# A change to a kernel

A Trainium2 kernel in raw Bass. Each change is traced through the code before it is run; then its result is given, and at the end why.

## The inputs

From the reference program:

~~~python
kernel_name = 'mk_prb_d4_jaxref_r8_b8c64a'
~~~

The reference program's inputs, by name, type and shape:

~~~text
L0_attn_x: float32 [16, 256, 128]
L0_attn_norm_weight: float32 [128]
L0_attn_Wk: float32 [64, 128]
L0_attn_Wv: float32 [128, 128]
L0_attn_Wq: float32 [64, 128]
L0_attn_eta: float32 [64]
L0_attn_Wout: float32 [128, 128]
L0_ffn_W1: float32 [512, 128]
L0_ffn_b1: float32 [512]
L0_ffn_W2: float32 [128, 512]
L0_ffn_b2: float32 [128]
L1_attn_norm_g: float32 [128]
L1_attn_norm_b: float32 [128]
L1_attn_qw: float32 [128, 128]
L1_attn_kw: float32 [128, 128]
L1_attn_vw: float32 [128, 128]
L1_attn_ow: float32 [128, 128]
L1_attn_ob: float32 [128]
L1_attn_ffn_norm_g: float32 [128]
L1_attn_ffn_norm_b: float32 [128]
L1_attn_w1: float32 [256, 128]
L1_attn_b1: float32 [256]
L1_attn_w2: float32 [128, 256]
L1_attn_b2: float32 [128]
L1_ffn_gate_w: float32 [128, 4]
L1_ffn_gate_b: float32 [4]
L1_ffn_dp_w1: float32 [128, 64]
L1_ffn_dp_b1: float32 [64]
L1_ffn_dp_w2: float32 [64, 1]
L1_ffn_dp_b2: float32 [1]
L1_ffn_ew1: float32 [4, 128, 256]
L1_ffn_eb1: float32 [4, 256]
L1_ffn_ew2: float32 [4, 256, 128]
L1_ffn_eb2: float32 [4, 128]
L2_attn_mem_W: float32 [128, 128]
L2_attn_mem_b: float32 [128]
L2_attn_P: float32 [10, 128]
L2_attn_Wi: float32 [128, 128]
L2_attn_bi: float32 [128]
L2_attn_Wl1: float32 [128, 128]
L2_attn_bl1: float32 [128]
L2_attn_Wl2: float32 [128, 128]
L2_attn_bl2: float32 [128]
L2_attn_Wo: float32 [128, 128]
L2_attn_bo: float32 [128]
L2_attn_fgate: float32 [1]
L2_attn_lrate: float32 [1]
L2_attn_Wg: float32 [128, 256]
L2_attn_bg: float32 [128]
L2_attn_W1: float32 [512, 128]
L2_attn_b1: float32 [512]
L2_attn_W2: float32 [128, 512]
L2_attn_b2: float32 [128]
L2_attn_g1: float32 [128]
L2_attn_be1: float32 [128]
L2_attn_g2: float32 [128]
L2_attn_be2: float32 [128]
L2_attn_g3: float32 [128]
L2_attn_be3: float32 [128]
L2_ffn_gate: float32 [128, 8]
L2_ffn_W1: float32 [8, 128, 512]
L2_ffn_b1: float32 [8, 512]
L2_ffn_W2: float32 [8, 512, 128]
L2_ffn_b2: float32 [8, 128]
L2_ffn_Ws1: float32 [128, 512]
L2_ffn_bs1: float32 [512]
L2_ffn_Ws2: float32 [512, 128]
L2_ffn_bs2: float32 [128]
L3_attn_w_qkv: float32 [384, 128]
L3_attn_b_qkv: float32 [384]
L3_attn_w_out: float32 [128, 128]
L3_attn_b_out: float32 [128]
L3_ffn_w1: float32 [8, 128, 512]
L3_ffn_b1: float32 [8, 512]
L3_ffn_w2: float32 [8, 512, 128]
L3_ffn_b2: float32 [8, 128]
L3_ffn_gate_w: float32 [128, 8]
L3_ffn_gate_b: float32 [8]
~~~

## The kernel

This version passes the check below. Parts that the changes do not touch are left out, as marked.

~~~python
from contextlib import ExitStack
import numpy as np
import concourse.bass as bass
from concourse import mybir
ALU = mybir.AluOpType
ACT = mybir.ActivationFunctionType
F32 = mybir.dt.float32
I32 = mybir.dt.int32
BF16 = mybir.dt.bfloat16
AX = mybir.AxisListType.X
T = 4096
NB, S = 16, 256
TW = 512
NT = T // TW
C = 8
NC = S // C
EARLY = [
    ("wk", 128), ("wq", 128), ("wv", 128), ("wout", 128), ("f1", 512), ("f2", 512),
    ("q1", 128), ("k1", 128), ("v1", 128), ("o1", 128), ("w11", 256), ("w12", 256),
    ("gw1", 4), ("dw1", 64), ("dw2", 1),
]
WEIGHTS = [
# ... lines 23 to 26 left out
BIASES = [
# ... lines 28 to 35 left out
CONSTS = [
# ... lines 37 to 41 left out
ECONSTS = [("sel", 1024), ("dq", 256), ("dk", 256)]
def offsets(table):
    at, n = {}, 0
    for name, w in table:
        at[name] = (n, w)
        n += w
    return at, n
WAT, NW = offsets(WEIGHTS)
EAT, NE = offsets(EARLY + ECONSTS)
BAT, NBI = offsets(BIASES)
CAT, NCO = offsets(CONSTS)
def constants():
# ... lines 54 to 82 left out
    c["desc"] = np.tile(8.0 - np.arange(8), (128, 1))
    c["par"] = (p[:, None] // 64 == (p[None, :] // C) % 2)
    c["i40"] = np.tile(np.arange(40)[None, :], (128, 1))
    c["pcol"] = p[:, None]
    c["colr"] = np.tile(np.concatenate([(p // 8) % 4 == r for r in range(4)])[None, :], (128, 1))
    c["colr"] = np.tile(c["colr"], 1)
    return {n: np.asarray(a, np.float32) for n, a in c.items()}
class Eng:
    def __init__(self, sem):
        self.sem, self.n, self.items = sem, 0, []
    def __call__(self, fn, *waits):
        self.items.append((fn, flat(waits), True))
        self.n += 1
        return (self.sem, self.n)
    def chain(self, fn, *waits):
        return self(fn, (self.sem, self.n), *waits)
    def last(self):
        return (self.sem, self.n)
    def dma(self, fn, tok, *waits):
        self.items.append((lambda e: fn(e).then_inc(tok[0], 16), flat(waits), False))
    def play(self, eng):
        seen = {}
        for fn, waits, counted in self.items:
            for sem, v in waits:
                if v > seen.get(id(sem), 0):
                    eng.wait_ge(sem, v)
                    seen[id(sem)] = v
            r = fn(eng)
            if counted:
                r.then_inc(self.sem, 1)
def flat(waits):
    out = []
    for w in waits:
        if isinstance(w, list):
            out += flat(w)
        elif w is not None:
            out.append(w)
    return out
class Ring:
    def __init__(self, ids):
        self.idle = [(k, []) for k in ids]
        self.n = len(self.idle)
    def get(self):
        return self.idle.pop(0)
    def free(self, k, *toks):
        self.idle.append((k, list(toks)))
    def reset(self):
        assert len(self.idle) == self.n
        self.idle = [(k, []) for k, _ in sorted(self.idle)]
def pipe(gens, depth):
    gens = iter(gens)
    live = []
    while True:
        if len(live) < depth:
            g = next(gens, None)
            if g is not None:
                live.append(g)
        if not live:
            return
        for g in list(live):
            if next(g, 1) is not None:
                live.remove(g)
def program(nc, xT, early, wts, bia, con, m1, m2, m3, outT):
    with ExitStack() as ctx:
        def sb(name, shape, dt=F32):
            return ctx.enter_context(nc.sbuf_tensor(name, shape, dt))
        def sem(name):
            return ctx.enter_context(nc.semaphore(name))
        A, V, G, P, SP = (Eng(sem("s_" + n)) for n in ("act", "dve", "pool", "pe", "sp"))
        BIG = [sb(f"big{i}", [128, T]) for i in range(8)]
        WT = sb("wt", [128, NW])
        BI = sb("bi", [128, NBI])
        CO = sb("co", [128, NCO])
        MW = sb("mw", [128, 8192])
        TMP = sb("tmp", [128, 9, TW])
        SM = sb("sm", [128, 1100])
        PS = ctx.enter_context(nc.psum_tensor("ps", [128, 8, 512], F32))
        def W(n, a=0, b=None):
            if n in EAT:
                o, w = EAT[n]
                return MW[:, 2048 + o + a:2048 + o + (w if b is None else b)]
            o, w = WAT[n]
            return WT[:, o + a:o + (w if b is None else b)]
        def B(n, a=0, b=None):
            o, w = BAT[n]
            return BI[:, o + a:o + (w if b is None else b)]
        def K(n, a=0, b=None):
            if n in EAT:
                return W(n, a, b)
            o, w = CAT[n]
            return CO[:, o + a:o + (w if b is None else b)]
        smat = [0]
        def small(n):
            a = smat[0]
            smat[0] += n
            assert smat[0] <= 1100
            return SM[:, a:a + n]
        PB = Ring(range(8))
        TB = Ring(range(9))
        RST = small(32)
        RR = Ring(range(8))
        def mm(out, lhsT, rhs, start=True, stop=True):
            return lambda e: e.matmul(out, lhsT, rhs, start=start, stop=stop)
        def mms(*fs):
            def go(e):
                for f in fs:
                    r = f(e)
                return r
            return go
        def act(out, in_, f, scale=1.0, bias=None, **kw):
            if f == ACT.Copy:
                return lambda e: e.activation(out, in_, f, scale=scale, **kw)
            return lambda e: e.activation(out, in_, f, bias=K("zero")[0:out.shape[0], :] if bias is None else bias,
                                          scale=scale, **kw)
        def tt(out, a, b, op):
            return lambda e: e.tensor_tensor(out, a, b, op)
        def ts(out, a, s1, s2, op0, op1=None):
            if op1 is None:
                return lambda e: e.tensor_scalar(out, a, s1, None, op0)
            return lambda e: e.tensor_scalar(out, a, s1, s2, op0, op1)
        def stt(out, a, s, b, op0, op1):
            return lambda e: e.scalar_tensor_tensor(out=out, in0=a, scalar=s, in1=b, op0=op0, op1=op1)
        def ttr(out, a, b, acc):
            return lambda e: e.tensor_tensor_reduce(out, a, b, 1.0, 0.0, ALU.mult, ALU.add, acc)
        def red(out, a, op=ALU.add):
            return lambda e: e.tensor_reduce(out, a, AX, op)
        def rcp(out, a):
            return lambda e: e.reciprocal(out, a)
        def tr(out, a):
            n = a.shape[0]
            return lambda e: e.transpose(out, a, K("ident")[0:n, 0:n])
        def cp(out, a):
            return lambda e: e.tensor_copy(out, a)
        MU, AD, SU, MX, MN = ALU.mult, ALU.add, ALU.subtract, ALU.max, ALU.min
        def bar():
            toks = [e.last() for e in (A, V, G, P)]
            for e in (A, V, G, P):
                e.items.append((lambda eng: None, toks, False))
            for r in (PB, TB, RR):
                r.reset()
            return toks
        def sl(t):
            return slice(t * TW, (t + 1) * TW)
        s_x, s_w, s_c, s_m1, s_m2, s_m3 = (sem(n) for n in ("d_x", "d_w", "d_c", "d_m1", "d_m2", "d_m3"))
        X = BIG[1]
# ... lines 228 to 235 left out
        def rstd_gen(sq, k, eps, mean, res, floor=None, n=TW):
# ... lines 237 to 254 left out
            res.append((b, p))
        def ln_gen(src, dst, t, eps=None, gb=None, rms=False, wait=()):
            s = sl(t)
            if not rms:
                b, w = PB.get()
                p = P(mm(PS[:, b, :], K("mean"), src[:, s]), w, *wait)
                yield
                v = V(tt(dst[:, s], src[:, s], PS[:, b, :], SU), p)
# ... lines 263 to 279 left out
            if gb is not None and len(gb) == 2:
                yield
                A(act(dst[:, s], dst[:, s], ACT.Identity, bias=gb[1]), v)
        def lin_gen(t, dst, w, src, f, bias=None, scale=1.0):
            b, wt = PB.get()
            p = P(mm(PS[:, b, :], w, src[:, sl(t)]), wt)
            yield
            a = A(act(dst[:, sl(t)], PS[:, b, :], f, bias=bias, scale=scale), p)
            PB.free(b, a)
        def ffn_gen(t, src, w1, b1, nh, func, w2, fin):
            bo, wo = PB.get()
            hs = []
# ... lines 292 to 310 left out
        pipe((ln_gen(X, XN, t) for t in range(NT)), 4)
        bar()
        pipe((ln_gen(XN, XR, t, eps=K("eps6"), gb=[B("nw")], rms=True) for t in range(NT)), 4)
# ... lines 314 to 332 left out
        pipe([g for t in range(NT) for g in (phi_gen(t, KB, W("wk"), EK), phi_gen(t, Q, W("wq")),
                                              lin_gen(t, VT, W("wv"), XR, ACT.Copy))], 4)
        qs = small(8)
# ... lines 336 to 346 left out
        RND = 12582912.0
# ... lines 348 to 354 left out
        def fin0(t):
            def f(b, p):
                V(stt(X[:, sl(t)], PS[:, b, :], B("f2b"), X[:, sl(t)], AD, AD), p)
                return V.chain(tt(X[:, sl(t)], X[:, sl(t)], XN[:, sl(t)], AD))
            return f
        pipe((ffn_gen(t, XN, lambda j: W("f1", 128 * j, 128 * j + 128), lambda j: B("f1b", j, j + 1), 4, ACT.Relu,
                      lambda j: W("f2", 128 * j, 128 * j + 128), fin0(t)) for t in range(NT)), 2)
        bar()
        def cv(buf, c, r=slice(0, 128)):
            return buf[r, 128 * c:128 * c + 128]
        U = BIG[7]
        Mst = U[:, 0:1024].rearrange("p (a d) -> p a d", a=8)
        Mun = U[:, 1024:2048].rearrange("p (a d) -> p a d", a=8)
        EKBL = U[:, 2048:3072].rearrange("p (a h f) -> p a h f", a=8, h=2)
        RT = [U[:, 3072:3776].rearrange("p (j x) -> p j x", j=8), TMP[:, 0:2, :].rearrange("p a n -> p (a n)")[:, 0:704]
              .rearrange("p (j x) -> p j x", j=8)]
        EXP = TMP[:, 2:4, :].rearrange("p a n -> p (a n)")[:, 0:704].rearrange("p (j x) -> p j x", j=8)
# ... lines 372 to 377 left out
        SC = [TMP[:, 6 + i, :] for i in range(2)]
# ... lines 379 to 381 left out
        KEM = [XN[:, 256 * i:256 * i + 256].rearrange("p (k n) -> p k n", k=2) for i in range(2)]
        def sv(i):
            o = SC[i]
            return dict(ek=o[:, 0:64], kap=o[:, 64:65], eb=o[:, 65:66], vs=o[:, 66:67], c=o[:, 67:68],
                        G=o[:, 68:92], e1=o[:, 92:172], rep=o[:, 172:252], B=o[:, 252:260], F=o[:, 260:268],
                        x=o[:, 268:356], t8=o[:, 356:364], kapn=o[:, 364:365], nB=o[:, 365:373],
                        K3=o[:, 373:400], C2=o[:, 400:424], d8=o[:, 424:432], u8=o[:, 432:440])
        st = small(64)
# ... lines 390 to 412 left out
        def outer(a, n, b, m):
            return (a.rearrange("p (x y) -> p x y", y=1).broadcast_to((128, n, m)),
                    b.rearrange("p (x y) -> p x y", x=1).broadcast_to((128, n, m)))
# ... lines 416 to 518 left out
        for _ in prep(0):
# ... lines 520 to 522 left out
        P_, q_ = Pst, qst
# ... lines 524 to 662 left out
        pipe((mo_gen(b_) for b_ in range(NB)), 4)
        bar()
        X = BIG[0]
        XG, XA, QF, KF, YF = BIG[2], BIG[3], BIG[4], BIG[5], BIG[6]
        XN = BIG[1]
        pipe((ln_gen(X, XN, t) for t in range(NT)), 4)
# ... lines 669 to 673 left out
        gsc = small(32)
        def group_norm(src, dst, g_, b_):
            for n in range(NB):
                V.chain(lambda e, n=n: e.bn_stats(bst, src[:, n * S:(n + 1) * S]))
# ... lines 678 to 715 left out
        pipe([g for t in range(NT) for g in (qk_gen(t, W("q1"), QF, "dq"), qk_gen(t, W("k1"), KF, "dk"))], 3)
        bar()
        AB = BIG[7]
        KM = [AB[:, 1024 * i:1024 * i + 1024].rearrange("p (r n) -> p r n", r=4) for i in range(2)]
        VM = [AB[:, 2048 + 1024 * i:3072 + 1024 * i].rearrange("p (a r n) -> p a r n", a=2, r=4) for i in range(2)]
        KT_ = [BIG[6][:, 256 * i:256 * i + 256].rearrange("p (a n) -> p a n", a=2) for i in range(2)]
        VTK = [BIG[6][:, 512 + 256 * i:768 + 256 * i].rearrange("p (a n) -> p a n", a=2) for i in range(2)]
        SBD = [BIG[6][:, 1024 + 128 * i:1152 + 128 * i] for i in range(2)]
        YT = [BIG[6][:, 1280 + 256 * i:1536 + 256 * i] for i in range(2)]
        S1 = [BIG[6][:, 1792 + 1024 * i:2816 + 1024 * i].rearrange("p (a r n) -> p a r n", a=2, r=4) for i in range(2)]
        setfree = [[], []]
# ... lines 727 to 789 left out
        pipe((ret_gen(n) for n in range(NB)), 2)
        bar()
        group_norm(XA, XG, B("fg1"), B("fb1"))
        def fin1(t):
            def f(b, p):
                v = V(stt(X[:, sl(t)], PS[:, b, :], B("b12"), X[:, sl(t)], AD, AD), p)
                return V.chain(tt(X[:, sl(t)], X[:, sl(t)], XA[:, sl(t)], AD))
            return f
# ... lines 798 to 800 left out
        R = [BIG[7][:, 256 * i:256 * i + 256] for i in range(8)]
        def r3(ap, n):
            return ap[:, 0:32 * n].rearrange("p (b e) -> p b e", e=n)
        def bc(ap, n):
            return ap.rearrange("p (b e) -> p b e", e=1).broadcast_to((128, 32, n))
        def logits(wt, n, bias, dst):
            p = P(mms(*[mm(PS[:, 0, n * k:n * k + n], XN[:, 128 * k:128 * k + 128], wt) for k in range(32)]))
            if bias is None:
                V.chain(cp(dst[:, 0:32 * n], PS[:, 0, 0:32 * n]), p)
            else:
                V.chain(tt(r3(dst, n), r3(PS[:, 0, :], n),
                           bias.rearrange("p (b e) -> p b e", b=1).broadcast_to((128, 32, n)), AD), p)
        def softmax8(lg, n, tmp):
            m, z = small(32), small(32)
            V.chain(red(m, r3(lg, n), MX))
            V.chain(tt(r3(lg, n), r3(lg, n), bc(m, n), SU))
            a = A(act(lg[:, 0:32 * n], lg[:, 0:32 * n], ACT.Exp), V.last())
            V.chain(red(z, r3(lg, n)), a)
            V.chain(rcp(z, z))
            V.chain(tt(r3(lg, n), r3(lg, n), bc(z, n), MU))
        def moe(n, nh, w1, b1, func, w2, b2, wtok, waits):
            def gen(t, e_):
                b, w = PB.get()
# ... lines 824 to 829 left out
                PB.free(b, a0)
                def fin(bo, p):
                    v = V(stt(TMP[:, kb, :], PS[:, bo, :], b2(e_), TMP[:, kb, :], AD, MU), p, a0)
                    v2 = V.chain(tt(X[:, sl(t)], X[:, sl(t)], TMP[:, kb, :], AD))
                    TB.free(kb, v2)
                    return v
# ... lines 836 to 890 left out
        pipe((ln_gen(X, XN, t) for t in range(NT)), 4)
# ... lines 892 to 894 left out
        def xt_gen(k, dst):
            b, w = PB.get()
            p = P(mms(*[tr(PS[:, b, 128 * j:128 * j + 128], XN[:, 128 * (k + j):128 * (k + j) + 128])
                        for j in range(4)]), w)
            yield
            a = A(act(dst[:, 128 * k:128 * k + 512], PS[:, b, :], ACT.Copy), p)
            PB.free(b, a)
        pipe((xt_gen(4 * k, XT) for k in range(8)), 2)
        bar()
        d_idx = nc.dram_tensor("d_idx", (4096,), mybir.dt.uint32).ap()
        d_xt = nc.dram_tensor("d_xt", (4096, 136), F32).ap()
        d_acc = nc.dram_tensor("d_acc", (4096, 128), F32).ap()
        d_xs = nc.dram_tensor("d_xs", (5120, 128), F32).ap()
        d_ys = nc.dram_tensor("d_ys", (5120, 128), F32).ap()
# ... lines 909 to 913 left out
        IX = small(32).bitcast(mybir.dt.uint32)
        def views(a, n, b, m):
            return (a[:, 0:n].rearrange("p (x y) -> p x y", y=1).broadcast_to((128, n, m)),
                    b.rearrange("p (x y) -> p x y", x=1).broadcast_to((128, n, m)))
# ... lines 918 to 922 left out
        V.chain(lambda e: e.memset(thr, 0.0))
        def b32(ap):
            return ap.rearrange("p (b e) -> p b e", b=1).broadcast_to((128, 32, 8))
        for bit in range(29, -1, -1):
# ... lines 927 to 934 left out
        def prefix(m, out, tmp):
            p = P(mms(mm(PS[:, 0, 0:256], K("lt"), m), mm(PS[:, 0, 256:512], K("one"), m)), V.last())
            V.chain(cp(tmp, PS[:, 0, 256:512]), p)
            x, y = tmp, out
            for sh in (1, 2, 4, 8, 16):
                V.chain(cp(y[:, 0:8 * sh], x[:, 0:8 * sh]))
                V.chain(tt(y[:, 8 * sh:256], x[:, 8 * sh:256], x[:, 0:256 - 8 * sh], AD))
                x, y = y, x
            V.chain(tt(x, x, PS[:, 0, 256:512], SU))
            V.chain(tt(out, x, PS[:, 0, 0:256], AD))
# ... lines 945 to 961 left out
        OH = BIG[4][:, :].bitcast(BF16).rearrange("p (x n) -> p x n", n=32)
        OL = BIG[5][:, :].bitcast(BF16).rearrange("p (x v n) -> p x v n", v=2, n=16)
        V.chain(tt(OH, *views(ph, 256, K("i40", 0, 32), 32), ALU.is_equal))
        LO = BIG[6][:, 0:2048].bitcast(BF16).rearrange("p (x n) -> p x n", n=16)
# ... lines 966 to 975 left out
        IDX = BIG[6][:, 2048:2048 + 32].bitcast(mybir.dt.uint32).rearrange("p (h l) -> p h l", h=2)
# ... lines 977 to 1006 left out
        def gx(e_):
            return BIG[3][:, 544 * e_:544 * e_ + 544] if e_ < 7 else BIG[7][:, 0:544]
        def experts2():
            YO = [BIG[5][:, 512 * i:512 * i + 512] for i in range(8)]
            def gen(e_):
# ... lines 1012 to 1035 left out
                kk, aa = hs[3]
                p = P(mm(PS[:, bo, :], MW[:, 4096 + 512 * e_ + 384:4096 + 512 * e_ + 512], TMP[:, kk, :],
                         start=False, stop=True), aa)
                TB.free(kk, p)
                yield
                k, w = TB.get()
                a = A(act(TMP[:, k, :], PS[:, bo, :], ACT.Identity, bias=B("m2b2", e_, e_ + 1)), p, w)
                yield
                p = P(mms(*[tr(PS[:, bo, 128 * q:128 * q + 128], TMP[:, k, 128 * q:128 * q + 128]) for q in range(4)]), a)
                TB.free(k, p)
                yield
                for q in range(4):
                    v = V(ts(YO[e_][:, 128 * q:128 * q + 128], PS[:, bo, 128 * q:128 * q + 128],
                             gx(e_)[:, 136 * q + 128 + e_:136 * q + 129 + e_], None, MU), p)
                PB.free(bo, v)
                before = (s_s[e_ - 1], 64) if e_ else (s_z, 64)
                for q in range(4):
                    c = 4 * e_ + q
                    src = YO[e_][:, 128 * q:128 * q + 128]
                    G.dma(lambda e, src=src, c=c: e.indirect_dma_start(
                        d_acc, bass.IndirectOffsetOnAxis(ap=IX[:, c:c + 1], axis=0), src, None, compute_op=AD),
                        (s_s[e_], 0), v, before)
            pipe((gen(e_) for e_ in range(8)), 2)
            s_a = sem("d_a")
            SP.dma(lambda e: e.dma_start(BIG[6][:, :].rearrange("p (b d) -> p b d", b=32),
                                         d_acc.rearrange("(b p) d -> p b d", p=128)), (s_a, 16), (s_s[7], 64), bar())
            for k in range(8):
                b, w = PB.get()
                p = P(mms(*[tr(PS[:, b, 128 * q:128 * q + 128], BIG[6][:, 512 * k + 128 * q:512 * k + 128 * q + 128])
                            for q in range(4)]), w, (s_a, 16))
                v = V(tt(X[:, 512 * k:512 * k + 512], X[:, 512 * k:512 * k + 512], PS[:, b, :], AD), p)
                PB.free(b, v)
        XP = DG[0:32, 0:2048].rearrange("p (b d) -> p b d", b=16)
        for q_ in range(4):
            b, w = PB.get()
            p = P(mms(*[tr(PS[0:32, b, 128 * j:128 * j + 128],
                           XN[:, 256 * (4 * q_ + j) + 96:256 * (4 * q_ + j) + 128]) for j in range(4)]), w)
            a = A(act(XP[:, 4 * q_:4 * q_ + 4, :], PS[0:32, b, :].rearrange("p (b d) -> p b d", b=4), ACT.Copy), p)
            PB.free(b, a)
        bar()
        wm, wz = small(32), small(32)
        SCL = 128 ** -0.5
        def win_gen(k):
            half = k % 2
            nk = 160 if half else 128
            q0 = 128 * k
            b, w = PB.get()
            p = P(mm(PS[:, b, 0:nk], XN[:, q0:q0 + 128], XN[:, q0 + 128 - nk:q0 + 128]), w)
            yield
            kt, w = TB.get()
            sc_ = TMP[:, kt, 0:nk]
            v = V(stt(sc_, PS[:, b, 0:nk], SCL, K("band") if half else K("band0"), MU, AD), p, w)
            PB.free(b, v)
            v = V.chain(red(wm[:, k:k + 1], sc_, MX))
            v = V.chain(ts(wm[:, k:k + 1], wm[:, k:k + 1], -1.0, None, MU))
            yield
            a = A(act(sc_, sc_, ACT.Exp, bias=wm[:, k:k + 1], accum_out=wz[:, k:k + 1]), v)
            yield
            v = V(rcp(wz[:, k:k + 1], wz[:, k:k + 1]), a)
            v = V.chain(ts(sc_, sc_, wz[:, k:k + 1], None, MU))
            yield
            b, w = PB.get()
            fs = [tr(PS[:, b, 0:128], sc_[:, nk - 128:nk])]
            if half:
                fs.append(tr(PS[0:32, b, 128:256], sc_[:, 0:32]))
            p = P(mms(*fs), v, w)
            yield
            a = A(act(TMP[:, kt, 256:384], PS[:, b, 0:128], ACT.Copy), p)
            if half:
                a = A(act(TMP[0:32, kt, 384:512], PS[0:32, b, 128:256], ACT.Copy), p)
            yield
            fs = [mm(PS[:, b, 256:384], XT3[:, k, :], TMP[:, kt, 256:384], stop=not half)]
            if half:
                fs.append(mm(PS[:, b, 256:384], XP[:, k // 2, :], TMP[0:32, kt, 384:512], start=False))
            p = P(mms(*fs), a)
            TB.free(kt, p)
            yield
            v = V(tt(X1[:, q0:q0 + 128], PS[:, b, 256:384], XN[:, q0:q0 + 128], AD), p)
            PB.free(b, v)
        pipe((win_gen(k) for k in range(32)), 4)
        bar()
        pipe((ln_gen(X1, X1, t, gb=[B("g21"), B("be21")]) for t in range(NT)), 4)
        bar()
        def kn_gen(src, dst, n0, n):
            k, w = TB.get()
            a = A(act(TMP[:, k, 0:n], src[:, n0:n0 + n], ACT.Square), w)
            yield
            res = []
            yield from rstd_gen(a, k, None, False, res, 1e-12, n)
            b, p = res[0]
            v = V(tt(dst[:, n0:n0 + n], src[:, n0:n0 + n], PS[:, b, 0:n], MU), p)
            PB.free(b, v)
        pk = small(50)
# ... lines 1129 to 1131 left out
        bim = small(1)
        V(tt(bim, B("memb"), B("bi"), SU))
        bar()
        DF = DG
        def mem_gen(kn, kp, h1, h2, df, n0, n):
            s = slice(n0, n0 + n)
            b, w = PB.get()
            p = P(mm(PS[:, b, 0:n], W("wi"), kn[:, s]), w)
            yield
            k, w = TB.get()
            a = A(act(TMP[:, k, 0:n], PS[:, b, 0:n], ACT.Identity, bias=B("bi")), p, w)
            PB.free(b, a)
            yield
            b, w = PB.get()
            p = P(mm(PS[:, b, 0:n], W("wl1"), TMP[:, k, 0:n]), a, w)
            yield
            k2, w = TB.get()
            a = A(act(TMP[:, k2, 0:n], PS[:, b, 0:n], ACT.Silu, bias=B("bl1")), p, w)
            PB.free(b, a)
            yield
            b, w = PB.get()
            p = P(mm(PS[:, b, 0:n], W("wl2"), TMP[:, k2, 0:n]), a, w)
            TB.free(k2, p)
            yield
            a = A(act(h2[:, s], PS[:, b, 0:n], ACT.Silu, bias=B("bl2")), p)
            PB.free(b, a)
            yield
            b, w = PB.get()
            p = P(mm(PS[:, b, 0:n], W("memT"), h2[:, s]), a, w)
            yield
            v = V(stt(df[:, s], PS[:, b, 0:n], B("memb"), TMP[:, k, 0:n], AD, SU), p)
            PB.free(b, v)
            TB.free(k, v)
# ... lines 1165 to 1169 left out
        PB = Ring(range(7))
        def gr_gen(k, n, h2, df):
            s = slice(128 * k, 128 * k + n)
            b, w = PB.get()
            p = P(mms(tr(PS[0:n, b, 0:128], h2[:, s]),
                      tr(PS[0:n, b, 128:256], df[:, s])), w)
            yield
            kt, w = TB.get()
            a = A(act(TMP[0:n, kt, 0:256], PS[0:n, b, 0:256], ACT.Copy), p, w)
            PB.free(b, a)
            yield
            last = n != 128
            p = P(mm(PS[:, 7, 0:128], TMP[0:n, kt, 0:128], TMP[0:n, kt, 128:256], start=(k == 0 and not last), stop=last), a)
            TB.free(kt, p)
        pipe([gr_gen(k, 128, H2, DF) for k in range(32)] + [gr_gen(0, 10, ph2, pdf)], 3)
        wnew = TMP[:, 8, 0:128]
# ... lines 1186 to 1192 left out
        PB = Ring(range(8))
        TB = Ring(range(8))
        MO = KN
        def mo2_gen(t):
# ... lines 1197 to 1200 left out
            k, w = TB.get()
            a = A(act(TMP[:, k, :], PS[:, b, :], ACT.Identity, bias=B("memb")), p, w)
            PB.free(b, a)
            yield
            b, w = PB.get()
            p = P(mm(PS[:, b, :], W("wo2"), TMP[:, k, :]), a, w)
            yield
            a = A(act(MO[:, s], PS[:, b, :], ACT.Identity, bias=B("bo2")), p)
            PB.free(b, a)
            yield
# ... lines 1211 to 1213 left out
            yield
            a = A(act(TMP[:, k, :], PS[:, b, :], ACT.Sigmoid, bias=B("bg")), p)
            PB.free(b, a)
            yield
            v = V(tt(DG[:, s], X1[:, s], MO[:, s], SU), a)
            v = V.chain(tt(DG[:, s], DG[:, s], TMP[:, k, :], MU))
            TB.free(k, v)
# ... lines 1221 to 1223 left out
        pipe((mo2_gen(t) for t in range(NT)), 3)
        bar()
        TB = Ring(range(9))
        X2 = DG
        pipe((ln_gen(DG, X2, t, gb=[B("g22"), B("be22")]) for t in range(NT)), 4)
        bar()
        def fin2(t):
            def f(b, p):
                return V(stt(H1[:, sl(t)], PS[:, b, :], B("b22"), X2[:, sl(t)], AD, AD), p)
            return f
# ... lines 1234 to 1236 left out
        pipe((ln_gen(H1, H1, t, gb=[B("g23"), B("be23")]) for t in range(NT)), 4)
        bar()
        fetch2()
        def fin2s(t):
            def f(b, p):
                v = V(stt(X[:, sl(t)], PS[:, b, :], B("bs2"), X[:, sl(t)], AD, AD), p)
                return V.chain(tt(X[:, sl(t)], X[:, sl(t)], H1[:, sl(t)], AD))
            return f
# ... lines 1245 to 1248 left out
        mw_free = bar()
        SP.dma(lambda e: e.dma_start(MW[:, :], m3), (s_m3, 16), mw_free, (s_m2, 16))
        pipe((ln_gen(X, XN, t) for t in range(NT)), 4)
        bar()
        XU = BIG[5]
# ... lines 1254 to 1259 left out
        p3 = r3(R[0], 8)
        V.chain(red(m, p3, MX))
        V.chain(tt(p3, p3, bc(m, 8), ALU.is_equal))
        V.chain(tt(p3, p3, K("desc").rearrange("p (b e) -> p b e", b=1).broadcast_to((128, 32, 8)), MU))
        V.chain(red(m, p3, MX))
        V.chain(tt(p3, p3, bc(m, 8), ALU.is_equal))
        SCR = BIG[7][:, 3072:4096]
# ... lines 1267 to 1269 left out
        EXI, IXP = SCR[:, 600:640].bitcast(I32), IX
        V.chain(red(cnt, R[0].rearrange("p (b e) -> p e b", e=8)))
        p = P(mm(PS[:, 1, 0:8], K("one"), cnt), V.last())
        V.chain(ts(e1, PS[:, 1, 0:8], 127.0, None, AD), p)
        V.chain(cp(nt.bitcast(I32), e1))
        V.chain(ts(e1.bitcast(I32), nt.bitcast(I32), 7, None, ALU.arith_shift_right))
        V.chain(cp(nt, e1.bitcast(I32)))
        V.chain(cp(e1, nt))
        x, y = e1, e2
        for sh in (1, 2, 4):
            V.chain(cp(y[:, 0:sh], x[:, 0:sh]))
            V.chain(tt(y[:, sh:8], x[:, sh:8], x[:, 0:8 - sh], AD))
            x, y = y, x
        pre, tot = R[1], R[2]
        prefix(R[0], pre, tot)
        V.chain(tt(y, x, nt, SU))
        V.chain(ts(y, y, 128.0, None, MU))
        V.chain(tt(r3(pre, 8), r3(pre, 8), b32(y), AD))
        V.chain(tt(pre, pre, R[0], MU))
        V.chain(red(m, r3(pre, 8)))
        vix = V.chain(cp(IXP, m))
        for k in range(32):
            G.dma(lambda e, k=k: e.indirect_dma_start(
                d_xs, bass.IndirectOffsetOnAxis(ap=IXP[:, k:k + 1], axis=0), XU3[:, k, :], None),
                (s_sx, 0), vix, A.last(), (s_zx, 80))
        V.chain(tt(oh, *views(K("i40"), 40, x, 8), ALU.is_ge))
        V.chain(red(expf, oh))
        V.chain(ts(expf, expf, 7.0, None, MN))
        V.chain(cp(EXI, expf))
        V.chain(tt(oh, *views(expf, 40, K("i40", 0, 8), 8), ALU.is_equal))
        V.chain(ts(ohT, expf, K("pcol"), None, ALU.is_equal))
        pr4 = TMP[:, 0:3, :].rearrange("p a n -> p (a n)")[:, 0:1280].rearrange("p (i j e) -> p i j e", j=4, e=8)
        V.chain(tt(pr4, oh.rearrange("p i (j e) -> p i j e", j=1).broadcast_to((128, 40, 4, 8)),
                   B("m3b1").rearrange("p (i e j) -> p i j e", i=1, e=8).broadcast_to((128, 40, 4, 8)), MU))
        V.chain(red(b1t, pr4))
        bar()
        XSA, XSB = BIG[6], BIG[7][:, 2048:3072]
        xs3 = d_xs.rearrange("(i p) d -> p i d", p=128)
        ys3 = d_ys.rearrange("(i p) d -> p i d", p=128)
        def tile(i):
            return XSA[:, 128 * i:128 * i + 128] if i < 32 else XSB[:, 128 * (i - 32):128 * (i - 31)]
        for g_ in range(5):
            sbv = (XSA[:, 1024 * g_:1024 * g_ + 1024] if g_ < 4 else XSB).rearrange("p (i d) -> p i d", i=8)
            SP.dma(lambda e, g_=g_, sbv=sbv: e.dma_start(sbv, xs3[:, 8 * g_:8 * g_ + 8, :]), (s_lx[g_], 16), (s_sx, 512))
        QF, KF, VF, CF = BIG[2], BIG[3], BIG[4], BIG[5]
        pipe([g for t in range(NT) for g in (lin_gen(t, QF, W("qkv", 0, 128), XN, ACT.Identity, bias=B("bqkv", 0, 1)),
                                              lin_gen(t, KF, W("qkv", 128, 256), XN, ACT.Identity, bias=B("bqkv", 1, 2)))], 4)
        VF3 = VF[:, :].rearrange("p (b d) -> p b d", b=32)
        def v3_gen(k):
            b, w = PB.get()
            p = P(mms(*[mm(PS[:, b, 128 * j:128 * j + 128], XN[:, 128 * (k + j):128 * (k + j) + 128], W("qkv", 256, 384))
                        for j in range(4)]), w)
            yield
            v = V(tt(VF3[:, k:k + 4, :], PS[:, b, :].rearrange("p (b d) -> p b d", b=4),
                     B("bv3").rearrange("p (b d) -> p b d", b=1).broadcast_to((128, 4, 128)), AD), p)
            PB.free(b, v)
        pipe((v3_gen(4 * k) for k in range(8)), 2)
        bar()
        def e3_gen(i):
            b, w = PB.get()
            p = P(tr(PS[:, b, 0:128], tile(i)), w, (s_lx[i // 8], 16), (s_m3, 16))
            yield
            k, w = TB.get()
            a = A(act(TMP[:, k, 0:128], PS[:, b, 0:128], ACT.Copy), p, w)
            yield
            def first(e, k=k, b=b):
                x = e.value_load(EXI[0:1, i:i + 1], min_val=0, max_val=7)
                return e.matmul(PS[:, b, :], TMP[:, k, 0:128], MW[:, bass.ds(x * 512, 512)], start=True, stop=True)
            p = P(first, a)
            TB.free(k, p)
            yield
            k, w = TB.get()
            v = V(cp(TMP[:, k, :], PS[:, b, :]), p, w)
            yield
            p = P(mms(*[tr(PS[:, b, 128 * j:128 * j + 128], TMP[:, k, 128 * j:128 * j + 128]) for j in range(4)]), v)
            yield
            for j in range(4):
                if j % 4 == 3:
                    v = V(ts(TMP[:, k, 384:512], PS[:, b, 384:512], b1t[:, i, 3:4], 0.0, AD, MX), p, a)
                else:
                    a = A(act(TMP[:, k, 128 * j:128 * j + 128], PS[:, b, 128 * j:128 * j + 128], ACT.Relu,
                              bias=b1t[:, i, j:j + 1]), p)
            PB.free(b, a, v)
            yield
            b, w = PB.get()
            def second(e, k=k, b=b):
                x = e.value_load(EXI[0:1, i:i + 1], min_val=0, max_val=7)
                e.matmul(PS[:, b, 0:128], ohT[:, i:i + 1].broadcast_to((128, 128)), W("b2r"), start=True, stop=False)
                for j in range(4):
                    r = e.matmul(PS[:, b, 0:128], TMP[:, k, 128 * j:128 * j + 128],
                                 MW[:, bass.ds(x * 512 + (4096 + 128 * j), 128)], start=False, stop=(j == 3))
                return r
            p = P(second, a, v, w)
            TB.free(k, p)
            yield
            v = V(cp(tile(i), PS[:, b, 0:128]), p)
            PB.free(b, v)
            if i % 8 == 7:
                g_ = i // 8
                sbv = (XSA[:, 1024 * g_:1024 * g_ + 1024] if g_ < 4 else XSB).rearrange("p (i d) -> p i d", i=8)
                SP.dma(lambda e: e.dma_start(ys3[:, 8 * g_:8 * g_ + 8, :], sbv), (s_wy, 16 * g_ + 16), v)
        pipe((e3_gen(i) for i in range(40)), 4)
        for e_ in (A, V, G, P):
            e_.items.append((lambda eng: None, [(s_wy, 80)], False))
        bar()
        YG = BIG[1][:, :].rearrange("p (b d) -> p b d", b=32)
        def y3_gather(k):
            G.dma(lambda e: e.indirect_dma_start(
                YG[:, k, :], None, d_ys, bass.IndirectOffsetOnAxis(ap=IXP[:, k:k + 1], axis=0)), (s_gy, 0), (s_wy, 80))
        EN = CF
        esum = small(8)
        def en_gen(t):
            k, w = TB.get()
            a = A(act(TMP[:, k, :], QF[:, sl(t)], ACT.Square), w)
            yield
            b, w = PB.get()
            p = P(mm(PS[:, b, :], K("s8"), TMP[:, k, :]), a, w)
            TB.free(k, p)
            yield
            a = A(act(EN[:, sl(t)], PS[:, b, :], ACT.Sqrt, accum_out=esum[:, t:t + 1]), p)
            PB.free(b, a)
        pipe((en_gen(t) for t in range(NT)), 3)
        bar()
        et = small(2)
        V(red(et[:, 0:1], esum))
        p = P(mm(PS[:, 0, 0:1], K("one"), et[:, 0:1]), V.last())
        V(ts(et[:, 1:2], PS[:, 0, 0:1], 0.1 / (128.0 * T), None, MU), p)
        V.chain(ts(EN[:, :], EN[:, :], et[:, 1:2], None, ALU.is_gt))
        V.chain(tt(KF[:, :], KF[:, :], EN[:, :], MU))
        bar()
        ISQ = float(np.float32(1.0) / np.sqrt(np.float32(8.0)))
        QM = [BIG[6][:, 1024 * i:1024 * i + 1024].rearrange("p (r n) -> p r n", r=4) for i in range(2)]
        VM = [BIG[6][:, 2048 + 1024 * i:3072 + 1024 * i].rearrange("p (a r n) -> p a r n", a=2, r=4) for i in range(2)]
        PP = [BIG[7][:, 512 * i:512 * i + 512].rearrange("p (a n) -> p a n", a=2) for i in range(8)]
        PTT = [BIG[5][:, 512 * i:512 * i + 512].rearrange("p (a n) -> p a n", a=2) for i in range(8)]
        prg = Ring(range(8))
        ptr = Ring(range(8))
        mxr = Ring(range(8))
        mx = small(16)
        ZZ = [small(32) for _ in range(2)]
        setfree = [[], []]
        con_ = {}
        def at_gen(n, h_):
            i = n % 2
            c0 = n * S
            g_, r = h_ // 4, h_ % 4
            r32 = slice(32 * g_, 32 * g_ + 32)
            if h_ == 0:
                w0 = setfree[i]
                vq = [V(ts(QM[i][:, q, :], QF[:, c0:c0 + S], K("rm", q, q + 1), None, MU), w0) for q in range(4)]
                gv = [G(tt(VM[i][:, h], VF3[:, 2 * n + h, :].rearrange("p (r n) -> p r n", r=1).broadcast_to((128, 4, 128)),
                           K("colr").rearrange("p (r n) -> p r n", r=4), MU), w0) for h in range(2)]
                y3_gather(2 * n)
                y3_gather(2 * n + 1)
                con_[n] = (vq, gv, w0) + PB.get()
            vq, gv, w0, bo, wo = con_[n]
            b, w = PB.get()
            p = P(mms(*[mm(PS[:, b, 256 * h:256 * h + 256], QM[i][r32, r, 128 * h:128 * h + 128],
                           KF[r32, c0:c0 + S]) for h in range(2)]), vq, w)
            yield
            m_, wm_ = mxr.get()
            mm_ = mx[:, 2 * m_:2 * m_ + 2]
            v = V(red(mm_, PS[:, b, :].rearrange("p (h n) -> p h n", h=2), MX), p, wm_)
            v = V.chain(ts(mm_, mm_, -ISQ, None, MU))
            yield
            kp, wp = prg.get()
            for h in range(2):
                a = A(act(PP[kp][:, h, :], PS[:, b, 256 * h:256 * h + 256], ACT.Exp, scale=ISQ,
                          bias=mm_[:, h:h + 1], accum_out=ZZ[i][:, 16 * h + h_:16 * h + h_ + 1]), v, wp, w0)
            mxr.free(m_, a)
            PB.free(b, a)
            yield
            b, w = PB.get()
            p = P(mms(*[tr(PS[:, b, 256 * jh + 128 * ih:256 * jh + 128 * ih + 128],
                           PP[kp][:, ih, 128 * jh:128 * jh + 128]) for jh in range(2) for ih in range(2)]), a, w)
            prg.free(kp, p)
            yield
            kt, wt = ptr.get()
            f = PTT[kt]
            if r % 2:
                a2 = A(act(f, PS[:, b, :].rearrange("p (a n) -> p a n", a=2), ACT.Copy), p, wt)
            else:
                a2 = V(cp(f, PS[:, b, :].rearrange("p (a n) -> p a n", a=2)), p, wt)
            PB.free(b, a2)
            yield
            py = P(mms(*[mm(PS[r32, bo, 0:256], VM[i][:, jh, r, r32], PTT[kt][:, jh, :],
                            start=(r == 0 and jh == 0), stop=(r == 3 and jh == 1)) for jh in range(2)]), a2, gv, wo)
            ptr.free(kt, py)
            if h_ < 15:
                return
            yield
            k2, w2 = TB.get()
            v = V(rcp(ZZ[i], ZZ[i]), a)
            v = V.chain(cp(TMP[:, k2, 0:256].rearrange("p (a d) -> p a d", d=8),
                           ZZ[i].rearrange("p (a d) -> p a d", d=1).broadcast_to((128, 32, 8))), w2)
            k, w = TB.get()
            a = A(act(TMP[:, k, 0:256], PS[:, bo, 0:256], ACT.Copy), py, w)
            p = P(mms(*[mm(PS[:, bo, 128 * h:128 * h + 128], TMP[:, k2, 128 * h:128 * h + 128], K("ident"))
                        for h in range(2)]), v, a)
            TB.free(k2, p)
            yield
            v = V(tt(TMP[:, k, 0:256], TMP[:, k, 0:256], PS[:, bo, 0:256], MU), p)
            yield
            p = P(mm(PS[:, bo, 0:256], W("w3o"), TMP[:, k, 0:256]), v)
            TB.free(k, p)
            yield
            v = V(stt(X[:, c0:c0 + S], PS[:, bo, 0:256], B("bo3"), X[:, c0:c0 + S], AD, AD), p)
            PB.free(bo, v)
            setfree[i] = [v, py, p]
        pipe((at_gen(n, h_) for n in range(NB) for h_ in range(16)), 6)
        bar()
        for k in range(8):
            b, w = PB.get()
            p = P(mms(*[tr(PS[:, b, 128 * q:128 * q + 128], YG[:, 4 * k + q, :]) for q in range(4)]), w, (s_gy, 512))
            v = V(tt(X[:, 512 * k:512 * k + 512], X[:, 512 * k:512 * k + 512], PS[:, b, :], AD), p)
            PB.free(b, v)
        done = bar()
        s_o = sem("d_o")
        SP.dma(lambda e: e.dma_start(outT, X[:, :]), (s_o, 16), done)
        SP.items.append((lambda eng: None, [(s_o, 16)], False))
        block = ctx.enter_context(nc.Block())
        @block.sync
        def _(e):
            SP.play(e)
        @block.scalar
        def _(e):
            A.play(e)
        @block.vector
        def _(e):
            V.play(e)
        @block.gpsimd
        def _(e):
            G.play(e)
        @block.tensor
        def _(e):
            P.play(e)
def kernel(**inp):
    import concourse.bacc as bacc
    from concourse.bass_utils import run_bass_kernel_spmd as run
    f = {k: np.asarray(v) for k, v in inp.items()}
    def pad(a):
        out = np.zeros((128, a.shape[1]), np.float32)
        out[:a.shape[0]] = a
        return out
    def blocks(a):
        n = a.shape[0] // 128
        return a.reshape(n, 128, a.shape[1]).transpose(1, 0, 2).reshape(128, -1)
    def col(a):
        return a.reshape(-1, 128).T
    def row(a):
        return np.broadcast_to(a.reshape(1, -1), (128, a.size))
    L0, L1, L2, L3 = "L0_attn_", "L1_attn_", "L2_attn_", "L3_attn_"
    w = dict(
        wk=np.concatenate([f[L0 + "Wk"].T] * 2, 1), wq=np.concatenate([f[L0 + "Wq"].T] * 2, 1), wv=f[L0 + "Wv"].T,
        wout=f[L0 + "Wout"].T, f1=f["L0_ffn_W1"].T, f2=blocks(f["L0_ffn_W2"].T),
        q1=f[L1 + "qw"].T, k1=f[L1 + "kw"].T, v1=f[L1 + "vw"].T, o1=f[L1 + "ow"].T, w11=f[L1 + "w1"].T,
        w12=blocks(f[L1 + "w2"].T), gw1=f["L1_ffn_gate_w"], dw1=f["L1_ffn_dp_w1"], dw2=pad(f["L1_ffn_dp_w2"]),
        wi=f[L2 + "Wi"].T, wl1=f[L2 + "Wl1"].T, wl2=f[L2 + "Wl2"].T, memT=f[L2 + "mem_W"].T, wo2=f[L2 + "Wo"].T,
        wg=blocks(f[L2 + "Wg"].T), w21=f[L2 + "W1"].T, w22=blocks(f[L2 + "W2"].T), gw2=f["L2_ffn_gate"],
        ws1=f["L2_ffn_Ws1"], ws2=blocks(f["L2_ffn_Ws2"]), pT=f[L2 + "P"].T,
        qkv=f[L3 + "w_qkv"].T, w3o=f[L3 + "w_out"].T, gw3=f["L3_ffn_gate_w"],
        b2r=pad(f["L3_ffn_b2"]))
    b = dict(
# ... lines 1533 to 1538 left out
        memb=col(f[L2 + "mem_b"]), bi=col(f[L2 + "bi"]), bl1=col(f[L2 + "bl1"]), bl2=col(f[L2 + "bl2"]),
        bo2=col(f[L2 + "bo"]), fgate=row(f[L2 + "fgate"]), lrate=row(f[L2 + "lrate"]), bg=col(f[L2 + "bg"]),
        b21=col(f[L2 + "b1"]), b22=col(f[L2 + "b2"]), g21=col(f[L2 + "g1"]), be21=col(f[L2 + "be1"]),
        g22=col(f[L2 + "g2"]), be22=col(f[L2 + "be2"]), g23=col(f[L2 + "g3"]), be23=col(f[L2 + "be3"]),
# ... lines 1543 to 1545 left out
        gb3=row(f["L3_ffn_gate_b"]), bv3=row(f[L3 + "b_qkv"][256:384]))
    def moe(w1, w2):
        e = w1.shape[0]
        return np.concatenate([w1.transpose(1, 0, 2).reshape(128, -1),
                               w2.reshape(e, -1, 128, 128).transpose(2, 0, 1, 3).reshape(128, -1)], 1)
    c = constants()
    arrays = {
        "xT": f["L0_attn_x"].reshape(NB, NC, C, 128).transpose(3, 1, 0, 2).reshape(128, T),
        "early": np.concatenate([w[n] for n, _ in EARLY] + [c[n] for n, _ in ECONSTS], 1),
        "wts": np.concatenate([w[n] for n, _ in WEIGHTS], 1),
# ... lines 1556 to 1563 left out
    args = [nc.dram_tensor(k, v.shape, F32, kind="ExternalInput").ap() for k, v in arrays.items()]
    args.append(nc.dram_tensor("outT", (128, T), F32, kind="ExternalOutput").ap())
    program(nc, *args)
    r = run(nc, [arrays], core_ids=[0])
    return np.ascontiguousarray(r.results[0]["outT"].T).reshape(NB, S, 128)
~~~

## The check

Each version is built for the chip and then run in the instruction-level simulator with its race detector on. The run must end, and the outputs must be finite and agree with the reference within bounds. A version can fail by a data race, a semaphore race, a deadlock, NaN or inf, wrong values, a read of memory that it has not written, or a refusal by the build. The simulator fills memory that was never written with NaN and refuses most reads of bytes that still belong to an earlier tile.

## Change 1, to the kernel above

~~~diff
--- before.py
+++ after.py
@@ -1398,85 +1398,144 @@
         V.chain(tt(KF[:, :], KF[:, :], EN[:, :], MU))
         bar()
         ISQ = float(np.float32(1.0) / np.sqrt(np.float32(8.0)))
-        QM = [BIG[6][:, 1024 * i:1024 * i + 1024].rearrange("p (r n) -> p r n", r=4) for i in range(2)]
-        VM = [BIG[6][:, 2048 + 1024 * i:3072 + 1024 * i].rearrange("p (a r n) -> p a r n", a=2, r=4) for i in range(2)]
-        PP = [BIG[7][:, 512 * i:512 * i + 512].rearrange("p (a n) -> p a n", a=2) for i in range(8)]
-        PTT = [BIG[5][:, 512 * i:512 * i + 512].rearrange("p (a n) -> p a n", a=2) for i in range(8)]
-        prg = Ring(range(8))
+        def half(buf, i):
+            return buf[:, 2048 * i:2048 * i + 2048].bitcast(BF16).rearrange("p (h n) -> p h n", h=16)
+        sets = [(half(MW, 0), half(MW, 1)), (half(MW, 2), half(MW, 3)), (half(BIG[5], 0), half(BIG[5], 1))]
+        PTT = [BIG[6][:, 512 * i:512 * i + 512].rearrange("p (a n) -> p a n", a=2) for i in range(8)]
+        AT = BIG[7]
+        PQ = [[AT[:, 768 * i + 384 * j:768 * i + 384 * j + 384].bitcast(BF16).rearrange("p (a n) -> p a n", a=3)
+               for j in range(2)] for i in range(2)]
+        V9 = [AT[:, 1536 + 288 * i:1824 + 288 * i].rearrange("p (a h d) -> p a h d", a=2, d=9) for i in range(2)]
+        RES = AT[:, 2112:2368]
+        M3 = [AT[:, 2368 + 128 * i:2496 + 128 * i].bitcast(BF16) for i in range(2)]
+        MXB = [AT[:, 2624 + 48 * i:2672 + 48 * i].bitcast(BF16).rearrange("p (a k h) -> p a k h", a=2, h=16)
+               for i in range(2)]
+        MX_ = [AT[:, 2720 + 32 * i:2752 + 32 * i].rearrange("p (a h) -> p a h", a=2) for i in range(2)]
+        MXR = AT[:, 2784:2816].rearrange("p (a h) -> p a h", a=2)
+        IDB = AT[:, 2816:2880].bitcast(BF16)
+        ZR = [AT[:, 2880 + 32 * i:2912 + 32 * i].rearrange("p (a h) -> p a h", a=2) for i in range(2)]
+        d_pt = nc.dram_tensor("d_pt", (NB, 2, 3, 128, 256), BF16).ap()
+        d_mr = nc.dram_tensor("d_mr", (NB, 48, 256), BF16).ap()
+        s_pw, s_st, s_mw, s_mr = ([sem(f"d_{n_}{i}") for i in range(2)] for n_ in ("pw", "st", "mw", "mr"))
+        V(cp(IDB, K("ident")))
+        for q_, k_ in sets:
+            V(lambda e, k_=k_: e.memset(k_[32:64], 1.0))
+        for i in range(2):
+            V(lambda e, i=i: e.memset(V9[i], 1.0))
+        bar()
         ptr = Ring(range(8))
-        mxr = Ring(range(8))
-        mx = small(16)
-        ZZ = [small(32) for _ in range(2)]
-        setfree = [[], []]
-        con_ = {}
+        v9free, setdone, maxtok, scored, bld = [[], []], {}, {}, {}, {}
+        QROW = (0, 0, 0, 1, 1, 2)
+        KROW = (0, 1, 2, 0, 1, 0)
+        def build(n):
+            i, st_ = n % 2, sets[n % 3]
+            c0 = n * S
+            k_ = n // 2
+            for j, src in ((0, QF), (1, KF)):
+                x_ = src[:, c0:c0 + S]
+                pq = PQ[i][j]
+                G.chain(cp(pq[:, 0, :], x_), *([(s_pw[i], 32 * k_)] if k_ else []))
+                G.chain(tt(RES, x_, pq[:, 0, :], SU))
+                G.chain(cp(pq[:, 1, :], RES))
+                G.chain(tt(RES, RES, pq[:, 1, :], SU))
+                g = G.chain(cp(pq[:, 2, :], RES))
+                SP.dma(lambda e, j=j, pq=pq: e.dma_start(d_pt[n, j].rearrange("a p n -> p a n"), pq), (s_pw[i], 0), g)
+            for j, rows in ((0, QROW), (1, KROW)):
+                for t, part in enumerate(rows):
+                    SP.dma(lambda e, j=j, t=t, part=part: e.dma_start(
+                        st_[j][8 * t:8 * t + 8], d_pt[n, j, part].rearrange("(h d) n -> d h n", d=8)),
+                        (s_st[i], 0), (s_pw[i], 32 * k_ + 32), setdone[n - 3] if n > 2 else None,
+                        scored[n - 2] if n > 1 else None)
+            bld[n] = (s_st[i], 192 * k_ + 192)
+        def max_gen(n, h_):
+            i = n % 2
+            qs, ks = sets[n % 3]
+            b, w = PB.get()
+            p = P(mms(*[mm(PS[:, b, 256 * a_:256 * a_ + 256], qs[0:48, h_, 128 * a_:128 * a_ + 128], ks[0:48, h_, :])
+                        for a_ in range(2)]), bld[n], w)
+            if h_ == 15:
+                scored[n] = p
+            yield
+            v = V(red(MX_[i][:, :, h_], PS[:, b, :].rearrange("p (h n) -> p h n", h=2), MX), p)
+            PB.free(b, v)
+            if h_ < 15:
+                return
+            yield
+            V.chain(ts(MX_[i], MX_[i], -1.0, None, MU))
+            V.chain(cp(MXB[i][:, :, 0, :], MX_[i]), maxtok.get(n - 2))
+            V.chain(tt(MXR, MX_[i], MXB[i][:, :, 0, :], SU))
+            V.chain(cp(MXB[i][:, :, 1, :], MXR))
+            V.chain(tt(MXR, MXR, MXB[i][:, :, 1, :], SU))
+            v = V.chain(cp(MXB[i][:, :, 2, :], MXR))
+            b, w = PB.get()
+            p = P(mms(*[mm(PS[0:48, b, 128 * a_:128 * a_ + 128], MXB[i][:, a_].rearrange("p k h -> p (k h)"), IDB)
+                        for a_ in range(2)]), v, w)
+            yield
+            k_ = n // 2
+            v = V(cp(M3[i][0:48, :], PS[0:48, b, 0:256]), p, *([(s_mw[i], 16 * k_)] if k_ else []))
+            PB.free(b, v)
+            maxtok[n] = p
+            SP.dma(lambda e: e.dma_start(d_mr[n], M3[i][0:48, :]), (s_mw[i], 0), v)
+            SP.dma(lambda e: e.dma_start(qs[48:51].rearrange("p h n -> p (h n)"),
+                                         d_mr[n].rearrange("(k h) n -> k (h n)", k=3)),
+                   (s_mr[i], 0), (s_mw[i], 16 * k_ + 16), setdone[n - 2] if n > 1 else None)
         def at_gen(n, h_):
             i = n % 2
             c0 = n * S
-            g_, r = h_ // 4, h_ % 4
-            r32 = slice(32 * g_, 32 * g_ + 32)
+            qs, ks = sets[n % 3]
             if h_ == 0:
-                w0 = setfree[i]
-                vq = [V(ts(QM[i][:, q, :], QF[:, c0:c0 + S], K("rm", q, q + 1), None, MU), w0) for q in range(4)]
-                gv = [G(tt(VM[i][:, h], VF3[:, 2 * n + h, :].rearrange("p (r n) -> p r n", r=1).broadcast_to((128, 4, 128)),
-                           K("colr").rearrange("p (r n) -> p r n", r=4), MU), w0) for h in range(2)]
                 y3_gather(2 * n)
                 y3_gather(2 * n + 1)
-                con_[n] = (vq, gv, w0) + PB.get()
-            vq, gv, w0, bo, wo = con_[n]
-            b, w = PB.get()
-            p = P(mms(*[mm(PS[:, b, 256 * h:256 * h + 256], QM[i][r32, r, 128 * h:128 * h + 128],
-                           KF[r32, c0:c0 + S]) for h in range(2)]), vq, w)
-            yield
-            m_, wm_ = mxr.get()
-            mm_ = mx[:, 2 * m_:2 * m_ + 2]
-            v = V(red(mm_, PS[:, b, :].rearrange("p (h n) -> p h n", h=2), MX), p, wm_)
-            v = V.chain(ts(mm_, mm_, -ISQ, None, MU))
-            yield
-            kp, wp = prg.get()
-            for h in range(2):
-                a = A(act(PP[kp][:, h, :], PS[:, b, 256 * h:256 * h + 256], ACT.Exp, scale=ISQ,
-                          bias=mm_[:, h:h + 1], accum_out=ZZ[i][:, 16 * h + h_:16 * h + h_ + 1]), v, wp, w0)
-            mxr.free(m_, a)
+                g = G(cp(V9[i][:, :, :, 0:8], VF3[:, 2 * n:2 * n + 2, :].rearrange("p a (h d) -> p a h d", d=8)), v9free[i])
+                con_[n] = (g,) + PB.get()
+            if h_ == 3 and n + 2 < NB:
+                build(n + 2)
+            g, bo, wo = con_[n]
+            b, w = PB.get()
+            p = P(mms(*[mm(PS[:, b, 256 * jh:256 * jh + 256], ks[0:51, h_, 128 * jh:128 * jh + 128], qs[0:51, h_, :])
+                        for jh in range(2)]), (s_mr[i], 16 * (n // 2) + 16), w)
+            yield
+            kt, wt = ptr.get()
+            a = A(act(PTT[kt], PS[:, b, :].rearrange("p (a n) -> p a n", a=2), ACT.Exp, scale=ISQ), p, wt)
             PB.free(b, a)
             yield
-            b, w = PB.get()
-            p = P(mms(*[tr(PS[:, b, 256 * jh + 128 * ih:256 * jh + 128 * ih + 128],
-                           PP[kp][:, ih, 128 * jh:128 * jh + 128]) for jh in range(2) for ih in range(2)]), a, w)
-            prg.free(kp, p)
-            yield
-            kt, wt = ptr.get()
-            f = PTT[kt]
-            if r % 2:
-                a2 = A(act(f, PS[:, b, :].rearrange("p (a n) -> p a n", a=2), ACT.Copy), p, wt)
-            else:
-                a2 = V(cp(f, PS[:, b, :].rearrange("p (a n) -> p a n", a=2)), p, wt)
-            PB.free(b, a2)
-            yield
-            py = P(mms(*[mm(PS[r32, bo, 0:256], VM[i][:, jh, r, r32], PTT[kt][:, jh, :],
-                            start=(r == 0 and jh == 0), stop=(r == 3 and jh == 1)) for jh in range(2)]), a2, gv, wo)
+            py = P(mms(*[mm(PS[:, bo, 144 * ih + 9 * h_:144 * ih + 9 * h_ + 9], PTT[kt][:, jh, 128 * ih:128 * ih + 128],
+                            V9[i][:, jh, h_, :], start=(jh == 0), stop=(jh == 1)) for ih in range(2) for jh in range(2)]),
+                   a, g, wo)
             ptr.free(kt, py)
             if h_ < 15:
                 return
-            yield
-            k2, w2 = TB.get()
-            v = V(rcp(ZZ[i], ZZ[i]), a)
-            v = V.chain(cp(TMP[:, k2, 0:256].rearrange("p (a d) -> p a d", d=8),
-                           ZZ[i].rearrange("p (a d) -> p a d", d=1).broadcast_to((128, 32, 8))), w2)
+            v9free[i] = [py]
+            setdone[n] = py
+            yield
+            c9 = PS[:, bo, 0:288].rearrange("p (a h d) -> p a h d", a=2, d=9)
+            v = V(rcp(ZR[i], c9[:, :, :, 8]), py)
             k, w = TB.get()
-            a = A(act(TMP[:, k, 0:256], PS[:, bo, 0:256], ACT.Copy), py, w)
-            p = P(mms(*[mm(PS[:, bo, 128 * h:128 * h + 128], TMP[:, k2, 128 * h:128 * h + 128], K("ident"))
-                        for h in range(2)]), v, a)
-            TB.free(k2, p)
-            yield
-            v = V(tt(TMP[:, k, 0:256], TMP[:, k, 0:256], PS[:, bo, 0:256], MU), p)
-            yield
-            p = P(mm(PS[:, bo, 0:256], W("w3o"), TMP[:, k, 0:256]), v)
+            c8 = TMP[:, k, 0:256].rearrange("p (a h d) -> p a h d", a=2, d=8)
+            v = V.chain(tt(c8, c9[:, :, :, 0:8],
+                           ZR[i].rearrange("p a (h d) -> p a h d", d=1).broadcast_to((128, 2, 16, 8)), MU), w)
+            yield
+            p = P(mms(*[tr(PS[:, bo, 128 * a_:128 * a_ + 128], TMP[:, k, 128 * a_:128 * a_ + 128]) for a_ in range(2)]), v)
+            yield
+            a = A(act(TMP[:, k, 256:512], PS[:, bo, 0:256], ACT.Copy), p)
+            yield
+            p = P(mm(PS[:, bo, 0:256], W("w3o"), TMP[:, k, 256:512]), a)
             TB.free(k, p)
             yield
             v = V(stt(X[:, c0:c0 + S], PS[:, bo, 0:256], B("bo3"), X[:, c0:c0 + S], AD, AD), p)
             PB.free(bo, v)
-            setfree[i] = [v, py, p]
-        pipe((at_gen(n, h_) for n in range(NB) for h_ in range(16)), 6)
+        con_ = {}
+        build(0)
+        build(1)
+        def order():
+            for n in range(NB):
+                for h_ in range(16):
+                    yield at_gen(n, h_)
+                    if n + 1 < NB and h_ < 8:
+                        yield max_gen(n + 1, 2 * h_)
+                        yield max_gen(n + 1, 2 * h_ + 1)
+        pipe((max_gen(0, h_) for h_ in range(16)), 6)
+        pipe(order(), 6)
         bar()
         for k in range(8):
             b, w = PB.get()
~~~

### Trace

**Step 1. Hunks.**
- Removed: QM, VM, PP, PTT in BIG[5], `prg`, `mxr`, `mx`, `ZZ`, `setfree`, and the waits `w0`, `wm_`, `wp`.
- Added buffers: three q/k `sets` as bf16 [128,16,256] (MW halves 0 to 3, BIG[5] halves 0 and 1); PTT moves to BIG[6]; small tables in AT = BIG[7]; DRAM `d_pt`, `d_mr`; semaphores `s_pw`, `s_st`, `s_mw`, `s_mr`, two each.
- Memsets, `IDB`, and a `bar()`.
- `build` (GpSimd split, SP DMAs), `max_gen` (scores and row max), a new `at_gen`, and `order()` with two pipes.

**Step 2. Do the AT ranges collide?** PQ fills 0 to 1536 (384 fp32 = 768 bf16 = 3×256). V9 is 2×16×9 = 288 each, to 2112. RES runs to 2368, M3 to 2624, MXB (96 bf16 = 48 words) to 2720, MX_ to 2784, MXR to 2816, IDB to 2880, ZR to 2944. All disjoint, and below column 3072 where SCR starts.

**Step 3. Are the reused buffers dead?** MW was read by e3's `first` and `second`; BIG[6] and BIG[7] tiles are covered by the `(s_wy, 80)` waits; EN in BIG[5] is last read by V's `tt(KF, KF, EN)`. A `bar()` follows each. `bar` puts no wait on SP. Could SP write `sets` early, against the memset `k_[32:64]`? Its first `d_pt` store waits on `g`, a GpSimd token after the new `bar()`, and the set loads wait on `s_pw` after that. The order holds transitively. `w3o` is not in EARLY, so `W` takes it from WT, not MW.

**Step 4. Are rows 48 to 50 right?** K rows 8t to 8t+8 for t = 0..5 cover partitions 0 to 47; the memset puts ones on 32 to 63, so 48 to 50 of ks stay ones in every reuse. The qs rows 48:51 come from `d_mr[n]` as "(k h) n -> k (h n)". MXB is laid out [a,k,h], flattened to 48 columns k·16+h, and the matmul with IDB yields row k·16+h, column query. The layouts agree. `QROW` and `KROW` pair 00, 01, 02, 10, 11, 20, leaving terms near 2^-24 of the product. The maximum is negated and split in three, so Exp with scale ISQ sees ISQ·(s − max). Values hold.

**Step 5. Semaphore `s_pw`.** Two stores per build give 32. Build 0 on index 0: wait 32. Build 2: GpSimd waits 32 before rewriting PQ[0], loads wait 64. Build 14: GpSimd waits 224, loads 256. The Trainium skill warns that two DMAs on one semaphore can fill an intermediate count. Here each threshold is the sum of everything issued so far, because later stores need later GpSimd work and SP has already passed the load wait. No early pass.

**Step 6. Semaphore `s_st`.** Twelve loads give 192. P waits 192 for n = 0; build(2) increments the same semaphore. Could those increments satisfy P's wait for n = 0? The loads of build(2) wait on `scored[0]`, a P token after that wait. Build(3) waits `scored[1]`. The same guard works to n = 15, with 192·7+192 = 1536. Closed by `scored[n - 2] if n > 1`.

**Step 7. `s_mw` and `s_mr`.** One 16 per n on each. V rewrites M3[i] only after `(s_mw[i], 16 * k_)`. The `s_mr` load for n+2 waits `setdone[n]`, which follows P's wait for n. No foreign increment meets either wait.

**Step 8. Set reuse.** Build(3) overwrites set 0, read by at_gen(0): the load waits `setdone[0]`. max_gen(0) finished earlier on P. The row 48:51 load waits `setdone[n - 2]`, later on P than n−3's last read. Max matmuls read only rows 0:48, so they do not meet that write.

**Step 9. Python keys and emission order.** build(n+2) runs when at_gen(n,3) first steps, needing `setdone[n-1]`, set in the third step of at_gen(n-1,15). Between them come at_gen(n,0), two max, at_gen(n,1), two max, at_gen(n,2), two max: ten generators from start to start, one append per round at most, so the key exists. `scored[n]` is set during block n−1, or the first pipe for n = 0. `con_` is made before `build(0)`. At n = 14 and 15 no build is made.

**Step 10. Can a cycle form?** SP order around block n: stores and loads of n+2, then the max rows of n+1. The loads wait on `setdone[n-1]` and `scored[n]`, both earlier P work not needing the later SP items. GpSimd's V9 copy waits on block n−2. P's wait for `s_mr` of n comes after the P work producing those rows: max_gen(n,15) starts with at_gen(n-1,7), at least eight generators ahead of at_gen(n,0). No cycle is visible.

**Step 11. Banks and rings.** Each live generator holds at most one scratch bank, plus one or two `bo`; depth 6 gives at most 8, and only one starts per round, so far fewer. PTT's ring of 8 suffices. TB and PB are all returned before `bar()`, satisfying `assert len(self.idle) == self.n`.

**Step 12. PSUM accumulation in `bo`.** For each head the order is ih 0: start, add; ih 1: start, add. The Trainium skill says that a first matmul clears the bank's bits, not its data, and that a matmul adds where the bit is set. Each two-matmul group is finished before the next start, in one `mms`. Earlier columns keep their data. Columns reach 288 of 512.

**Step 13. The tail.** `rcp` reads column 8 (ones in V9 are never overwritten, the copy writes 0:8). `tt` has one PSUM input and one from SBUF, within the skill's limit of one PSUM tensor for VectorE. The transposes overwrite `bo` after that `v`; ACT copies out, then w3o writes after `a`. Channel order 8h+d is what w3o expected before. GpSimd's compute here touches only SBUF: it writes PQ, RES, V9.

**Step 14. MX_ and MXB reuse.** The reductions into MX_[i] are not chained, but the h = 15 `V.chain` waits for all of them, and block n−2's readers are earlier on V behind later chain waits. MXB waits `maxtok.get(n - 2)`; `flat` drops None.

**Step 15. Weighing.** Left-out lines (bodies of rstd_gen, moe and others) do not decide this. No fault was found. The riskiest access is the set load shared over `s_st` and three rotating sets, closed by `setdone[n - 3]` and `scored[n - 2]`. The residual doubt is builder treatment of mixed fp32 and bf16 operands in GpSimd `tensor_tensor`, on which the Trainium skill does not say. The forecast is a pass.

Verdict before the run: it passes the check (chance of passing: 82 in 100).

### Result

The version passed the check.

## Why change 1 passed

A near version failed with a semaphore race:

~~~text
SemaphoreRace: SP (I-144) increments semaphore 143:d_st0 from 192 to 208 and is not ordered after PE (I-28795)'s wait for it >= 192, which can be met by SP (I-110) (incremented it to 16), SP (I-111) (incremented it to 32), SP (I-112) (incremented it to 48), SP (I-113) (incremented it to 64), SP (I-114) (incremented it to 80), SP (I-115) (incremented it to 96), SP (I-116) (incremented it to 112), SP (I-117) (incremented it to 128), SP (I-118) (incremented it to 144), SP (I-119) (incremented it to 160), SP (I-120) (incremented it to 176), SP (I-121) (incremented it to 192) and also by SP (I-111) (incremented it to 32), SP (I-112) (incremented it to 48), SP (I-113) (incremented it to 64), SP (I [cut]
~~~

From that version to this one (the hunks that bear on the fault; 4 others are left out):

~~~diff
--- before.py
+++ after.py
@@ -1425,5 +1425,5 @@
         bar()
         ptr = Ring(range(8))
-        v9free, setdone, maxtok, bld = [[], []], {}, {}, {}
+        v9free, setdone, maxtok, scored, bld = [[], []], {}, {}, {}, {}
         QROW = (0, 0, 0, 1, 1, 2)
         KROW = (0, 1, 2, 0, 1, 0)
@@ -1445,5 +1445,6 @@
                     SP.dma(lambda e, j=j, t=t, part=part: e.dma_start(
                         st_[j][8 * t:8 * t + 8], d_pt[n, j, part].rearrange("(h d) n -> d h n", d=8)),
-                        (s_st[i], 0), (s_pw[i], 32 * k_ + 32), setdone.get(n - 3))
+                        (s_st[i], 0), (s_pw[i], 32 * k_ + 32), setdone[n - 3] if n > 2 else None,
+                        scored[n - 2] if n > 1 else None)
             bld[n] = (s_st[i], 192 * k_ + 192)
         def max_gen(n, h_):
@@ -1453,4 +1454,6 @@
             p = P(mms(*[mm(PS[:, b, 256 * a_:256 * a_ + 256], qs[0:48, h_, 128 * a_:128 * a_ + 128], ks[0:48, h_, :])
                         for a_ in range(2)]), bld[n], w)
+            if h_ == 15:
+                scored[n] = p
             yield
             v = V(red(MX_[i][:, :, h_], PS[:, b, :].rearrange("p (h n) -> p h n", h=2), MX), p)
~~~

The version holds because reuse of the load semaphore is tied to the reader's progress. Each build adds 192 to `s_st[i]` through twelve SP DMAs, and block n+2 uses the same semaphore as block n. PE's score matmuls wait on `bld[n]`, which is 192 for block 0. If block 2's loads could increment before that wait was passed and before block 0's increments had all arrived, increments from two blocks could meet it.

The near version did exactly this. Its loads waited only on `(s_pw[i], 32 * k_ + 32)` and `setdone.get(n - 3)`, which is None for block 2. The message shows SP (I-144) raising `d_st0` from 192 to 208, not ordered after PE (I-28795)'s wait for 192. I-144 is likely the first set load of block 2 and the wait that of block 0's scores; the message names no block.

The passing version records `scored[n] = p` at head 15 and makes each load wait on `scored[n - 2] if n > 1 else None`. That PE token comes after block n−2's wait, so a new increment cannot precede it. The deciding rule comes from the message: an increment that an earlier wait does not count, but that could help to meet it, must be ordered after that wait or after the increments that the wait counts. The Trainium skill gives the hardware reason: with two DMAs in flight on one semaphore, the later one's completions can fill the earlier one's count.

The trace in hindsight. The forecast was right. Step 6 decided it: it asked whether build(2)'s increments could satisfy block 0's wait for 192, and closed on `scored[n - 2] if n > 1`, the very line that the near version lacked. The recount agrees: 12 × 16 = 192 per build, 192·7 + 192 = 1536 at the end, AT in use up to column 2944, ten places from `at_gen(n-1,15)` to `at_gen(n,3)`. Step 15's doubt about mixed fp32 and bf16 operands in GpSimd `tensor_tensor` is settled for this build and simulator by the pass; a chip was not run. No closing step rested on left-out lines.

To carry over. When DMA loads for several blocks share a counting semaphore, check that each later block's increments wait for a token issued after the earlier block's wait on that semaphore, or for the increments that this wait counts, not only for the data buffer to be free.
